# A change to a kernel

A Trainium2 kernel in raw Bass. Each change is traced through the code before it is run; then its result is given, and at the end why.

## The inputs

The reference program's inputs, by name, type and shape:

~~~text
x: float32 [3327, 128]
adj: float32 [3327, 3327]
L0_gnn_W: float32 [128, 128]
L0_gnn_b: float32 [128]
L1_gnn_Wq: float32 [1024, 128]
L1_gnn_Wk: float32 [1024, 128]
L1_gnn_Wv: float32 [1024, 128]
L1_gnn_Wo: float32 [128, 1024]
L2_gnn_W: float32 [128, 128]
L2_gnn_b: float32 [128]
L3_gnn_weight: float32 [128, 128]
L3_gnn_att_src: float32 [1, 128]
L3_gnn_att_dst: float32 [1, 128]
~~~

## The kernel

This version passes the check below. Parts that the changes do not touch are left out, as marked.

~~~python
from contextlib import ExitStack
import concourse.bass as bass
from concourse import mybir
F32 = mybir.dt.float32
F32R = mybir.dt.float32r
ALU = mybir.AluOpType
ACT = mybir.ActivationFunctionType
AX = mybir.AxisListType
P = 128
N = 3327
F = 128
BLOCKS = -(-N // P)
NP = BLOCKS * P
FULL = (BLOCKS - 1) * P
LAST = N - FULL
HALF = BLOCKS // 2
HEADS = 8
BATCHES = 128
QCOLS = HEADS * F
VG = HEADS + 1
SCALE = float(F) ** -0.5
EPS = 1e-5
BANK = 512
SPLITS = 2
PARTS = SPLITS * HEADS
KROWS = SPLITS * PARTS
SCORE_ROWS = KROWS + SPLITS
LOWER = P // 2
GROUPS = NP * P
VROWS = NP + 2
LOAD = 16
PART_BUFS = 4
EDGE_LOADS = 3
# ... lines 34 to 46 stand in the diff
    def __call__(self, ins):
        self.n += 1
        ins.then_inc(self.sem, 1)
        self.eng.wait_ge(self.sem, self.n)
class Memory:
    def __init__(self, nc, stack):
        self.nc, self.stack, self.used = nc, stack, []
        stack.callback(self.clear)
    def clear(self):
        if self.used:
            self.nc.clear_and_free_semaphores(self.used)
            self.nc.all_engine_barrier()
    def sb(self, name, shape, dt=F32):
        return self.stack.enter_context(self.nc.sbuf_tensor(name, list(shape), dt))
    def sem(self, name):
        self.used.append(self.nc.alloc_semaphore(name))
        return self.used[-1]
    def sems(self, name, n):
        return [self.sem(f"{name}{k}") for k in range(n)]
def bcast(ap, n):
    p, a = ap.shape
    return ap.unsqueeze(2).to_broadcast([p, a, n])
def inverse_root(nc, link, root, tmp, value):
    v = nc.vector
    link(v.reciprocal(root, root))
    link(v.tensor_tensor(tmp, root, root, ALU.mult))
    link(v.tensor_tensor(tmp, tmp, value, ALU.mult))
    link(v.tensor_scalar(tmp, tmp, -0.5, 1.5, ALU.mult, ALU.add))
    link(v.tensor_tensor(root, root, tmp, ALU.mult))
def layer_norm(nc, dve, link, x, sq, norm):
    v = nc.vector
    stat, tmp, rstd = norm.stat, norm.tmp, norm.rstd
    link(v.reduce_sum(stat[:, :], x[:, :, :], AX.X))
    link(v.tensor_scalar(stat[:, :], stat[:, :], 1.0 / F, None, ALU.mult))
# ... lines 81 to 86 left out
    v.tensor_tensor(x[:, :, :], x[:, :, :], bcast(rstd[:, :], F), ALU.mult).then_inc(norm.done, 1)
# ... lines 88 to 90 left out
class Norm:
    def __init__(self, mem, name):
        self.stat, self.tmp, self.rstd = (mem.sb(f"{name}_{x}", [P, BLOCKS]) for x in ("stat", "tmp", "rstd"))
        self.var_ready, self.root_ready, self.done = (mem.sem(f"{name}_{x}") for x in (
            "var_ready", "root_ready", "norm_done"))
def setup_phase(nc, keep, x_in, b0, b2, att_src, att_dst, o_rows):
    with ExitStack() as stack:
        mem = Memory(nc, stack)
        tail = mem.sb("o_tail", [VG, P])
        zeroed, ident_made, loaded = mem.sem("zeroed"), mem.sem("ident_made"), mem.sem("setup_loaded")
# ... lines 101 to 114 left out
        def _(sp):
            sp.dma_start(keep.bias0[:, :], b0.partition_broadcast(P)).then_inc(loaded, LOAD)
            sp.dma_start(keep.bias2[:, :], b2.partition_broadcast(P)).then_inc(loaded, LOAD)
            sp.dma_start(keep.att_src[:, :], att_src[0].partition_broadcast(P)).then_inc(loaded, LOAD)
            sp.dma_start(keep.att_dst[:, :], att_dst.rearrange("a f -> f a")).then_inc(loaded, LOAD)
            sp.wait_ge(zeroed, 2)
            sp.dma_start(keep.x[:, 0:BLOCKS - 1, :], x_in[0:FULL].rearrange("(i p) f -> p i f", p=P)
                         ).then_inc(loaded, LOAD)
            sp.dma_start(keep.x[0:LAST, BLOCKS - 1, :], x_in[FULL:N]).then_inc(loaded, LOAD)
            sp.dma_start(o_rows[:, N * P:NP * P], tail[:, :]).then_inc(loaded, LOAD)
            sp.wait_ge(loaded, 7 * LOAD)
def adjacency_phase(nc, keep, adj, adj_t):
    regular = adj[0:FULL].rearrange("(i p) m -> i p m", p=P)
    flat_t = adj_t.rearrange("i p j q -> i p (j q)")
    with ExitStack() as stack:
        mem = Memory(nc, stack)
# ... lines 131 to 134 left out
        loaded = mem.sems("adj_loaded", 2)
        padded, summed = mem.sem("adj_padded"), mem.sem("adj_summed")
        turned = mem.sems("half_turned", 2)
        copied = mem.sems("half_copied", 2)
        stored = mem.sems("adj_stored", 2)
# ... lines 140 to 142 left out
        def _(sp):
            def load(i, b):
                sp.dma_start(nat[b][:, 0:N], regular[i]).then_inc(loaded[b], LOAD)
# ... lines 146 to 148 left out
            def store(i, b):
                for h in range(2):
                    sp.wait_ge(copied[h], i + 1)
                sp.dma_start(flat_t[i], tr[b][:, :]).then_inc(stored[b], LOAD)
            load(0, 0)
            load(1, 1)
            with sp.Fori(0, BLOCKS // 2 - 2) as t:
                for b in range(2):
                    store(2 * t + b, b)
                    free(2 * t + b + 2)
                    load(2 * t + b + 2, b)
            store(BLOCKS - 4, 0)
            free(BLOCKS - 2)
            load(BLOCKS - 2, 0)
            store(BLOCKS - 3, 1)
            free(BLOCKS - 1)
            sp.wait_ge(padded, 3)
            sp.dma_start(nat[1][0:112, 0:N], adj[FULL:FULL + 112]).then_inc(loaded[1], LOAD)
            sp.dma_start(nat[1][112:LAST, 0:N], adj[FULL + 112:N]).then_inc(loaded[1], LOAD)
            store(BLOCKS - 2, 0)
            store(BLOCKS - 1, 1)
            for b in range(2):
                sp.wait_ge(stored[b], LOAD * BLOCKS // 2)
        @block.tensor
        def _(pe):
            def turn(i, b, loads):
                pe.wait_ge(loaded[b], loads)
                for h in range(2):
                    pe.wait_ge(copied[h], i)
                    for j in range(HALF * h, HALF * (h + 1)):
                        col = 2048 * h + P * (j - HALF * h)
                        ins = nc.tensor.transpose(keep.ps[:, col:col + P], nat[b][:, P * j:P * (j + 1)],
                                                  keep.ident[:, :])
                    ins.then_inc(turned[h], 1)
            pe.wait_ge(padded, 2)
            with pe.Fori(0, BLOCKS // 2 - 1) as t:
                for b in range(2):
                    turn(2 * t + b, b, (t + 1) * LOAD)
            turn(BLOCKS - 2, 0, BLOCKS // 2 * LOAD)
            turn(BLOCKS - 1, 1, (BLOCKS // 2 + 1) * LOAD)
        @block.scalar
        def _(act):
            with act.Fori(0, BLOCKS // 2) as t:
                for b in range(2):
                    act.wait_ge(stored[b], t * LOAD)
# ... lines 194 to 203 left out
        def _(dve):
            def row_sum(i, b, loads):
                dve.wait_ge(loaded[b], loads)
# ... lines 207 to 212 left out
            with dve.Fori(0, BLOCKS // 2 - 1) as t:
# ... lines 214 to 229 left out
def gcn_phase(nc, keep, adj_t, weight, deg, bias, inner):
# ... lines 231 to 233 left out
    with ExitStack() as stack:
        mem = Memory(nc, stack)
# ... lines 236 to 244 left out
        loaded, acc_ready = mem.sems(name + "loaded", 2), mem.sems(name + "acc_ready", 2)
        added, scaled, done = mem.sems(name + "added", 2), mem.sems(name + "scaled", 2), mem.sems(name + "done", 2)
        chain = mem.sem(name + "chain")
        ps = keep.ps
        w_col = NP
        acc = [ps[:, BANK * b:BANK * b + F] for b in range(2)]
        block = stack.enter_context(nc.Block())
        @block.sync
        def _(sp):
            sp.dma_start(w[:, :], weight).then_inc(w_loaded, LOAD)
            with sp.Fori(0, BLOCKS // 2) as t:
                for b in range(2):
                    sp.wait_ge(acc_ready[b], t)
                    sp.dma_start(tile[b][:, :, :].rearrange("p j q -> p (j q)"),
                                 flat_t[2 * t + b]).then_inc(loaded[b], LOAD)
        @block.tensor
        def _(pe):
# ... lines 262 to 270 left out
            for i in range(BLOCKS):
                ins = nc.tensor.matmul(ps[:, P * i:P * (i + 1)], x_t[:, i, :], rhs[:, :], start=True, stop=True)
            ins.then_inc(projected, 1)
            pe.wait_ge(z_ready, 1)
            with pe.Fori(0, BLOCKS // 2) as t:
                for b in range(2):
                    pe.wait_ge(loaded[b], (t + 1) * LOAD)
                    pe.wait_ge(added[b], t)
                    for j in range(BLOCKS):
                        ins = nc.tensor.matmul(acc[b], tile[b][:, j, :], z[:, j, :],
                                               start=j == 0, stop=j == BLOCKS - 1)
                    ins.then_inc(acc_ready[b], 1)
        @block.vector
        def _(dve):
# ... lines 285 to 300 left out
            with dve.Fori(0, BLOCKS // 2) as t:
# ... lines 302 to 324 left out
def projection_phase(nc, keep, weights, parts_of, norms_of, v_ext):
    with ExitStack() as stack:
        mem = Memory(nc, stack)
# ... lines 328 to 338 left out
        stored = mem.sems("qk_stored", PART_BUFS)
        v_projected, v_copied, v_stored = mem.sem("v_projected"), mem.sem("v_copied"), mem.sems("v_stored", 2)
        ps = keep.ps
        units = 2 * BLOCKS
        v_groups = [(r, min(r + BANK, NP)) for r in range(0, NP, BANK)]
        per_group = BANK // P
        def slot(u):
            return ps[:, QCOLS * (u % 3):QCOLS * (u % 3 + 1)]
        def part(b, s):
            return parts[b][:, s].rearrange("p h c -> p (h c)").bitcast(F32R)
        def v_bank(h, rows):
            at = BANK * (6 + h % 2)
# ... lines 351 to 357 left out
        def _(sp):
            for n, weight in enumerate(weights):
                sp.dma_start(w[:, n], weight.rearrange("(c h) f -> c h f", h=HEADS)).then_inc(w_loaded, LOAD)
            for u in range(units):
# ... lines 362 to 369 left out
                if g is not None:
                    begin, end = v_groups[g]
# ... lines 372 to 376 left out
                    sp.dma_start(v_ext[lower:P, begin + 1:end + 1], v_rows[g % 2][lower:P, 0:end - begin, :]
                                 ).then_inc(v_stored[g % 2], LOAD)
            for b in range(PART_BUFS):
                sp.wait_ge(stored[b], units // PART_BUFS * 2 * LOAD)
# ... lines 381 to 383 left out
        def _(pe):
            for i in range(BLOCKS):
                ins = nc.tensor.transpose(ps[:, P * i:P * (i + 1)], keep.x[:, i, :], keep.ident[:, :])
            ins.then_inc(x_turned, 1)
            pe.wait_ge(w_loaded, 3 * LOAD)
            pe.wait_ge(x_copied, 3)
            for n in range(3):
                for h in range(HEADS):
                    col = QCOLS * n + P * h
                    ins = nc.tensor.transpose(ps[:, col:col + P], w[:, n, h, :], keep.ident[:, :])
            ins.then_inc(w_turned, 1)
            pe.wait_ge(w_copied, 2)
            for u in range(units):
# ... lines 397 to 399 left out
                for c in range(0, QCOLS, BANK):
                    ins = nc.tensor.matmul(slot(u)[:, c:c + BANK], x_t[:, P * i:P * (i + 1)],
                                           w_t[:, u % 2, c // P:(c + BANK) // P, :].rearrange("p h c -> p (h c)"),
                                           start=True, stop=True)
                ins.then_inc(projected, 1)
                g = v_group_after(u)
                if g is not None:
                    begin, end = v_groups[g]
                    for h in range(HEADS):
                        if HEADS * g + h >= 2:
                            pe.wait_ge(v_copied, HEADS * g + h - 1)
                        nc.tensor.matmul(v_bank(h, end - begin), w_t[:, 2, h, :], x_t[:, begin:end],
                                         start=True, stop=True).then_inc(v_projected, 1)
        @block.scalar
        def _(act):
            act.wait_ge(x_turned, 1)
            nc.scalar.activation(x_t[:, 0:4 * BANK], ps[:, 0:4 * BANK], ACT.Copy).then_inc(x_copied, 1)
# ... lines 417 to 420 left out
            for u in range(units):
                b = u % PART_BUFS
                if u >= PART_BUFS:
                    act.wait_ge(stored[b], u // PART_BUFS * 2 * LOAD)
                act.wait_ge(projected, u + 1)
                nc.scalar.activation(part(b, 0), slot(u), ACT.Copy
# ... lines 427 to 429 left out
                nc.scalar.activation(square[u % 2][:, :, :].rearrange("p h c -> p (h c)"), slot(u), ACT.Square
                                     ).then_inc(squared, 1)
                g = v_group_after(u)
                if g is not None:
                    begin, end = v_groups[g]
                    if g >= 2:
                        act.wait_ge(v_stored[g % 2], 2 * LOAD * (g // 2))
                    for h in range(HEADS):
                        act.wait_ge(v_projected, HEADS * g + h + 1)
                        nc.scalar.activation(v_rows[g % 2][:, 0:end - begin, h], v_bank(h, end - begin), ACT.Copy
# ... lines 440 to 445 left out
        def _(dve):
# ... lines 447 to 449 left out
            v.tensor_copy(x_t[:, 4 * BANK:N], ps[:, 4 * BANK:N]).then_inc(x_copied, 1)
# ... lines 451 to 453 left out
            for u in range(units):
                b = u % PART_BUFS
                if u >= PART_BUFS:
                    dve.wait_ge(stored[b], u // PART_BUFS * 2 * LOAD)
                dve.wait_ge(rounded, u + 1)
                dve.wait_ge(squared, u + 1)
                v.tensor_tensor(part(b, 1), slot(u), part(b, 0), ALU.subtract).then_inc(rested, 1)
                v.reduce_sum(norm[b][:, :], square[u % 2][:, :, :].rearrange("p h c -> p c h"), AX.X
                             ).then_inc(normed, 1)
def by_batch(parts):
    return bass.AP(parts.tensor, 0, [[N, BATCHES], [GROUPS, PARTS], [1, NP]])
def load_k(sp, tile, row, k_d, sem):
    for a in range(SPLITS):
        sp.dma_start(tile[row + PARTS * a:row + PARTS * (a + 1), :], k_d).then_inc(sem, LOAD)
def load_q(sp, tile, row, n, q_d, sem):
    for a in range(KROWS // HEADS):
        s = a // SPLITS
        sp.dma_start(tile[row + HEADS * a:row + HEADS * (a + 1), 0:n], q_d[HEADS * s:HEADS * (s + 1)]).then_inc(sem, LOAD)
K_LOADS, Q_LOADS = SPLITS, KROWS // HEADS
def row_max_phase(nc, keep, adj, k_parts, q_parts, top):
    k_of, q_of = by_batch(k_parts), by_batch(q_parts)
    with ExitStack() as stack:
        mem = Memory(nc, stack)
        nat = mem.sb("max_nat", [P, NP])
        k_tile = [mem.sb(f"max_k{b}", [KROWS, NP]) for b in range(2)]
        q_tile = [mem.sb(f"max_q{b}", [KROWS, P]) for b in range(2)]
        junk = [mem.sb(f"max_junk{b}", [P, BANK]) for b in range(2)]
        segs = [mem.sb(f"max_segs{b}", [P, 8]) for b in range(2)]
        row_top = mem.sb("max_row_top", [P, BLOCKS, BATCHES])
        padded, loaded = mem.sem("max_padded"), mem.sems("max_loaded", 2)
        nat_loaded, nat_scaled = mem.sem("max_nat_loaded"), mem.sem("max_nat_scaled")
        scored, maxed = mem.sems("max_scored", 8), mem.sems("max_maxed", 8)
        topped, top_turned, top_copied = mem.sems("max_topped", 2), mem.sem("max_top_turned"), mem.sem("max_top_copied")
        ps = keep.ps
        pairs = BATCHES // 2
# ... lines 489 to 491 left out
        def _(sp):
            sp.wait_ge(padded, 1)
            with sp.Fori(0, BLOCKS) as i:
                for b in range(2):
                    sp.wait_ge(topped[b], i * pairs)
                sp.dma_start(nat[0:112, 0:N], adj[bass.ds(i * P, 112)]).then_inc(nat_loaded, LOAD)
                sp.dma_start(nat[112:127, 0:N], adj[bass.ds(i * P + 112, 15)]).then_inc(nat_loaded, LOAD)
                last_row = nc.s_assert_within(i * P + (P - 1) - i // (BLOCKS - 1), P - 1, N - 1,
                                              skip_runtime_bounds_check_because="i // 25 is 1 for the last i alone")
                sp.dma_start(nat[127:P, 0:N], adj[bass.ds(last_row, 1)]).then_inc(nat_loaded, LOAD)
                with sp.Fori(0, pairs) as t:
                    for b in range(2):
                        d = 2 * t + b
                        sp.wait_ge(topped[b], i * pairs + t)
                        load_k(sp, k_tile[b], 0, k_of[d], loaded[b])
                        load_q(sp, q_tile[b], 0, P, q_of[d, :, bass.ds(i * P, P)], loaded[b])
        @block.tensor
        def _(pe):
            with pe.Fori(0, BLOCKS) as i:
                with pe.Fori(0, pairs) as t:
                    for b in range(2):
                        pe.wait_ge(loaded[b], (i * pairs + t + 1) * ((K_LOADS + Q_LOADS) * LOAD))
                        for s, (j, n) in enumerate(blocks_of):
                            pe.wait_ge(maxed[s], i * BATCHES + 2 * t + b)
                            nc.tensor.matmul(ps[:, BANK * s:BANK * s + n * P], q_tile[b][:, :].bitcast(F32R),
                                             k_tile[b][:, P * j:P * (j + n)].bitcast(F32R),
                                             start=True, stop=True).then_inc(scored[s], 1)
            for b in range(2):
                pe.wait_ge(topped[b], BLOCKS * pairs)
            for i in range(BLOCKS):
                ins = nc.tensor.transpose(ps[:, P * i:P * (i + 1)], row_top[:, i, :], keep.ident[:, :])
            ins.then_inc(top_turned, 1)
# ... lines 524 to 527 left out
        def _(act):
            act.wait_ge(padded, 1)
            with act.Fori(0, BLOCKS) as i:
                act.wait_ge(nat_loaded, (i + 1) * (3 * LOAD))
                nc.scalar.activation(nat[:, :], nat[:, :], ACT.Copy, scale=2.0 / SCALE).then_inc(nat_scaled, 1)
        @block.vector
        def _(dve):
            v = nc.vector
            with dve.Fori(0, BLOCKS) as i:
                with dve.Fori(0, pairs) as t:
                    for b in range(2):
                        count = i * BATCHES + 2 * t + b
                        ready = count + 1
                        scaled = i + 1
                        for value in (count, ready, scaled):
                            dve.compute_val(value)
                        for s, (j, n) in enumerate(blocks_of):
# ... lines 545 to 548 left out
                            dve.wait_ge(scored[s], ready)
                            if s >= 2:
                                dve.wait_ge(maxed[s - 2], ready)
                            elif s < 2:
                                dve.wait_ge(maxed[6 + s], count)
                            v.tensor_tensor_reduce(
                                out=junk[s % 2][:, 0:cols], in0=ps[:, BANK * s:BANK * s + cols],
                                in1=nat[:, P * j:P * j + cols], scale=1.0, scalar=-3.0e38, op0=ALU.add,
                                op1=ALU.max, accum_out=segs[b][:, s:s + 1]).then_inc(maxed[s], 1)
                        for s in range(8):
                            dve.wait_ge(maxed[s], ready)
# ... lines 560 to 563 left out
def bound_phase(nc, keep, q_norms, k_norms, top, flag):
    with ExitStack() as stack:
        mem = Memory(nc, stack)
# ... lines 567 to 574 left out
        def _(sp):
            sp.dma_start(k_len[:, :], k_norms[0:BATCHES * N].rearrange("(d n) -> d n", n=N)).then_inc(k_loaded, LOAD)
            sp.dma_start(q_len[:, :], q_norms[0:BATCHES * N].rearrange("(d n) -> d n", n=N)).then_inc(q_loaded, LOAD)
# ... lines 578 to 600 left out
        @block.gpsimd
        def _(pool):
            pool.wait_ge(mosts, 2)
            nc.gpsimd.partition_all_reduce(all_most[:, :], most[:, :], P, bass.bass_isa.ReduceOp.max).then_inc(most_known, 1)
def shift_phase(nc, keep, top, q_shift):
    with ExitStack() as stack:
        mem = Memory(nc, stack)
        part = [mem.sb(f"s_part{s}", [P, NP]) for s in range(SPLITS)]
        rounded, rested, stored = mem.sem("s_rounded"), mem.sem("s_rested"), mem.sem("s_stored")
        block = stack.enter_context(nc.Block())
        @block.sync
        def _(sp):
            sp.wait_ge(rounded, 1)
            sp.dma_start(q_shift[0], part[0][:, :]).then_inc(stored, LOAD)
            sp.wait_ge(rested, 1)
            sp.dma_start(q_shift[1], part[1][:, :]).then_inc(stored, LOAD)
            sp.wait_ge(stored, SPLITS * LOAD)
        @block.vector
        def _(dve):
            v = nc.vector
            v.tensor_scalar(part[0][:, :].bitcast(F32R), top[:, :], -1.0, None, ALU.mult).then_inc(rounded, 1)
            dve.wait_ge(rounded, 1)
            v.scalar_tensor_tensor(out=part[1][:, :].bitcast(F32R), in0=top[:, :], scalar=-1.0,
                                   in1=part[0][:, :].bitcast(F32R), op0=ALU.mult, op1=ALU.subtract).then_inc(rested, 1)
def attention_phase(nc, keep, group, pool_blocks, adj_t, k_parts, q_parts, q_shift, v_ext, o_rows):
    first, chunks, nb = group
    width = nb * P
    acc_cols = nb * 32
    k_of, q_of = by_batch(k_parts), by_batch(q_parts)
    v_of = bass.AP(v_ext.tensor, VROWS * VG + (BATCHES - 1) * BLOCKS * VG,
                   [[(VROWS - BLOCKS) * VG, BATCHES], [VROWS * VG, P], [1, VG * BLOCKS]])
    o_of = bass.AP(o_rows.tensor, 0, [[N, BATCHES], [GROUPS, VG], [1, NP]])
    shift_of = q_shift.rearrange("s d n -> d s n")
# ... lines 634 to 639 stand in the diff
    pool_rank = [sum(by_pool[:j]) for j in range(BLOCKS)]
# ... lines 641 to 659 stand in the diff
        mem = Memory(nc, stack)
        adj_c = mem.sb(name + "adj", [P, BLOCKS, width])
# ... lines 662 to 682 stand in the diff
            b, j = divmod(k, BLOCKS)
            return (b * n_sets + set_of[j]) % ring
# ... lines 685 to 800 stand in the diff
                for k in range(units):
                    b, j = divmod(k, BLOCKS)
                    batch = (c * turns + t) * 2 + b
                    if by_pool[j]:
                        if factors and b == 0:
# ... lines 806 to 818 stand in the diff
                    turn(c, t, False)
        @block.gpsimd
        def _(pool):
            for b in range(2):
                nc.gpsimd.memset(k_tile[b][:, :], 1.0).then_inc(cleared, 1)
            if n_pool:
                with pool.Fori(0, chunks) as c:
                    with pool.Fori(0, turns) as t:
                        for k in range(units):
                            b, j = divmod(k, BLOCKS)
                            if by_pool[j]:
                                if b == 0:
                                    pool.wait_ge(factored, c * n_pool + (pool_rank[j] + 1))
                                pool.wait_ge(scores_exped, ((c * turns + t) * 2 + b) * n_pool + (pool_rank[j] + 1))
                                nc.gpsimd.tensor_tensor(flat(k), flat(k), adj_c[:, j, :],
                                                        ALU.mult).then_inc(multiplied, 1)
        @block.vector
        def _(dve):
            v = nc.vector
# ... lines 838 to 844 stand in the diff
                    for k in range(units):
                        b, j = divmod(k, BLOCKS)
                        batch = (c * turns + t) * 2 + b
# ... lines 848 to 862 stand in the diff
    with ExitStack() as stack:
        mem = Memory(nc, stack)
        w = mem.sb("wo", [P, P, HEADS])
        w_t = mem.sb("wo_t", [P, HEADS, F])
        o = [mem.sb(f"o_rows{b}", [P, VG, P]) for b in range(2)]
        inv = [mem.sb(f"o_inv{b}", [P, P]) for b in range(2)]
        o_t = [mem.sb(f"o_t{b}", [P, HEADS, P]) for b in range(2)]
        sq = mem.sb("wo_sq", [P, BLOCKS, F])
        norm = Norm(mem, "wo")
        w_loaded, w_turned, w_copied = mem.sem("wo_loaded"), mem.sem("wo_turned"), mem.sem("wo_copied")
        loaded, inverted, scaled = mem.sems("o_loaded", 2), mem.sems("o_inverted", 2), mem.sems("o_scaled", 2)
        turned, copied = mem.sems("o_turned", 2), mem.sems("o_copied", 2)
        projected, added = mem.sems("o_projected", 2), mem.sems("o_added", 2)
        chain = mem.sem("wo_chain")
        ps = keep.ps
        block = stack.enter_context(nc.Block())
        @block.sync
        def _(sp):
            sp.dma_start(w[:, :, :].rearrange("p c h -> p (c h)"), wo).then_inc(w_loaded, LOAD)
            with sp.Fori(0, BLOCKS // 2) as t:
                for b in range(2):
                    sp.wait_ge(turned[b], t)
                    sp.dma_start(o[b][:, :, :], rows[2 * t + b]).then_inc(loaded[b], LOAD)
        @block.tensor
        def _(pe):
            pe.wait_ge(w_loaded, LOAD)
            for h in range(HEADS):
                ins = nc.tensor.transpose(ps[:, P * h:P * (h + 1)], w[:, :, h], keep.ident[:, :])
            ins.then_inc(w_turned, 1)
            pe.wait_ge(w_copied, 1)
            with pe.Fori(0, BLOCKS // 2) as t:
                for b in range(2):
                    pe.wait_ge(scaled[b], t + 1)
                    pe.wait_ge(copied[b], t)
                    for h in range(HEADS):
                        at = QCOLS * b + P * h
                        ins = nc.tensor.transpose(ps[:, at:at + P], o[b][:, h, :], keep.ident[:, :])
                    ins.then_inc(turned[b], 1)
                for b in range(2):
                    pe.wait_ge(copied[b], t + 1)
                    pe.wait_ge(added[b], t)
                    at = BANK * (4 + b)
                    for h in range(HEADS):
                        ins = nc.tensor.matmul(ps[:, at:at + F], o_t[b][:, h, :], w_t[:, h, :],
                                               start=h == 0, stop=h == HEADS - 1)
                    ins.then_inc(projected[b], 1)
        @block.scalar
        def _(act):
            act.wait_ge(w_copied, 1)
            with act.Fori(0, BLOCKS // 2) as t:
# ... lines 913 to 919 left out
        def _(dve):
# ... lines 921 to 923 left out
            with dve.Fori(0, BLOCKS // 2) as t:
                for b in range(2):
                    dve.wait_ge(loaded[b], (t + 1) * LOAD)
# ... lines 927 to 931 left out
                for b in range(2):
                    x_i = x[:, bass.ds(2 * t + b, 1), :].rearrange("p a f -> p (a f)")
                    dve.wait_ge(projected[b], t + 1)
                    v.tensor_tensor(x_i, ps[:, BANK * (4 + b):BANK * (4 + b) + F], x_i, ALU.add).then_inc(added[b], 1)
            for b in range(2):
                dve.wait_ge(added[b], BLOCKS // 2)
            layer_norm(nc, dve, Chain(dve, chain), x, sq, norm)
def edge_phase(nc, keep, adj, weight, out):
    regular = adj[0:FULL].rearrange("(i p) m -> i p m", p=P)
    x = keep.x
    with ExitStack() as stack:
        mem = Memory(nc, stack)
# ... lines 944 to 953 left out
        both = [mem.sb(f"e_both{b}", [P, NP]) for b in range(2)]
        sq = both[0][:, :].rearrange("p (i f) -> p i f", f=F)
# ... lines 956 to 966 left out
        loaded = mem.sems("e_loaded", EDGE_LOADS)
# ... lines 968 to 973 left out
        ps = keep.ps
        w_ps = by_dst_ps = ps[:, 7 * BANK:7 * BANK + P]
        half = 4 * BANK
        rows_of = [P] * (BLOCKS - 1) + [LAST]
        block = stack.enter_context(nc.Block())
        @block.sync
        def _(sp):
            sp.dma_start(w[:, :], weight).then_inc(w_loaded, LOAD)
            for i in range(BLOCKS):
# ... lines 983 to 985 left out
                if i < BLOCKS - 1:
                    sp.dma_start(nat[b][:, 0:N], regular[i]).then_inc(loaded[b], LOAD)
                else:
                    sp.dma_start(nat[b][0:112, 0:N], adj[FULL:FULL + 112]).then_inc(loaded[b], LOAD)
                    sp.dma_start(nat[b][112:LAST, 0:N], adj[FULL + 112:N]).then_inc(loaded[b], LOAD)
            sp.wait_ge(norm.done, 1)
# ... lines 992 to 997 left out
        def _(pe):
            for i in range(BLOCKS):
                ins = nc.tensor.transpose(ps[:, P * i:P * (i + 1)], x[:, i, :], keep.ident[:, :])
            ins.then_inc(x_turned, 1)
# ... lines 1002 to 1007 left out
            for i in range(BLOCKS):
                ins = nc.tensor.matmul(ps[:, P * i:P * (i + 1)], x_t[:, P * i:P * (i + 1)], w_t[:, :],
                                       start=True, stop=True)
            ins.then_inc(h_done, 1)
            pe.wait_ge(w_copied, 2)
            pe.wait_ge(h_copied, 2)
            for at in range(0, NP, BANK):
                end = min(at + BANK, NP)
                ins = nc.tensor.matmul(ps[:, at:end], by_dst[:, :], x_t[:, at:end], start=True, stop=True)
            ins.then_inc(dst_done, 1)
            pe.wait_ge(dst_copied, 1)
            pe.wait_ge(padded, EDGE_LOADS + 2)
            for i in range(BLOCKS):
                rows, begin, end = rows_of[i], i == 0, i == BLOCKS - 1
                pe.wait_ge(tau_ready, i + 1)
                for lo, to in ((0, 7 * BANK - NP), (7 * BANK - NP, DEN_COLS)):
                    for g in range(4):
                        ins = nc.tensor.matmul(ps[32 * g:32 * (g + 1), NP + lo:NP + to], ones[0:rows, :],
                                               tau[i % 2][0:rows, DEN_COLS * g + lo:DEN_COLS * g + to],
                                               start=begin, stop=end, skip_group_check=True)
                ins.then_inc(summed, 1)
                pe.wait_ge(both_ready, i + 1)
                for at in range(0, NP, BANK):
                    to = min(at + BANK, NP)
                    ins = nc.tensor.matmul(ps[:, at:to], h[0:rows, i, :], both[i % 2][0:rows, at:to],
                                           start=begin and to < NP, stop=end, skip_group_check=True)
                ins.then_inc(weighed, 1)
            pe.wait_ge(z_copied, 2)
            pe.wait_ge(den_copied, 1)
            for i in range(BLOCKS):
                ins = nc.tensor.transpose(ps[:, P * i:P * (i + 1)], z_t[:, P * i:P * (i + 1)], keep.ident[:, :])
            ins.then_inc(z_turned, 1)
# ... lines 1040 to 1042 left out
            for k in range(rest // P):
                ins = nc.tensor.matmul(ps[:, NP + k + 1:NP + k + 2], den_of[:, P * k:P * (k + 1)], keep.ones[:, :],
                                       start=True, stop=True)
            ins.then_inc(den_turned, 1)
        @block.scalar
        def _(act):
            a = nc.scalar
            act.wait_ge(x_turned, 1)
            a.activation(x_t[:, 0:half], ps[:, 0:half], ACT.Copy).then_inc(x_copied, 1)
            act.wait_ge(h_done, 1)
            flat_h = h[:, :, :].rearrange("p i f -> p (i f)")
            a.activation(flat_h[:, 0:half], ps[:, 0:half], ACT.Copy).then_inc(h_copied, 1)
# ... lines 1055 to 1058 left out
            for i in range(BLOCKS):
# ... lines 1060 to 1063 left out
                a.activation(edge[i % 2][:, :], edge[i % 2][:, :], ACT.Exp, bias=low_src[:, i:i + 1],
                             scale=1.0 - LEAK).then_inc(exped, 1)
            act.wait_ge(weighed, BLOCKS)
            a.activation(z_t[:, 0:half], ps[:, 0:half], ACT.Copy).then_inc(z_copied, 1)
# ... lines 1068 to 1075 left out
        def _(dve):
# ... lines 1077 to 1080 left out
            v.tensor_copy(x_t[:, half:NP], ps[:, half:NP]).then_inc(x_copied, 1)
# ... lines 1082 to 1087 left out
            v.tensor_copy(flat_h[:, half:NP], ps[:, half:NP]).then_inc(h_copied, 1)
# ... lines 1089 to 1096 left out
            for i in range(BLOCKS):
                b, rows = i % 2, rows_of[i]
# ... lines 1099 to 1101 left out
                dve.wait_ge(loaded[i % EDGE_LOADS], loads[i % EDGE_LOADS])
# ... lines 1103 to 1108 left out
                v.tensor_tensor(both[b][0:rows, :], tau[b][0:rows, :], nat_i[0:rows, :], ALU.mult).then_inc(both_ready, 1)
# ... lines 1110 to 1115 left out
            v.tensor_copy(z_t[:, half:NP], ps[:, half:NP]).then_inc(z_copied, 1)
            v.tensor_copy(den_rows[:, :], ps[:, NP:8 * BANK]).then_inc(den_copied, 1)
            dve.wait_ge(den_turned, 1)
            turned = ps[:, NP:8 * BANK].rearrange("p (k c) -> p c k", c=P)[:, 0:P:32, :]
# ... lines 1120 to 1126 left out
class Kept:
    def __init__(self, mem):
        self.ps = mem.stack.enter_context(mem.nc.psum_tensor("ps", [P, 8 * BANK], F32))
# ... lines 1130 to 1170 left out
def kernel(**inputs):
# ... lines 1172 to 1176 left out
    for name in INPUTS:
        a = np.ascontiguousarray(inputs[name])
        arrays["in_" + name] = a
        args.append(nc.dram_tensor("in_" + name, a.shape, mybir.dt.from_np(a.dtype), kind="ExternalInput").ap())
    args.append(nc.dram_tensor("out", (N, F), F32, kind="ExternalOutput").ap())
# ... lines 1182 to 1184 left out
~~~

## The check

Each version is built for the chip and then run in the instruction-level simulator with its race detector on. The run must end, and the outputs must be finite and agree with the reference within bounds. A version can fail by a data race, a semaphore race, a deadlock, NaN or inf, wrong values, a read of memory that it has not written, or a refusal by the build. The simulator fills memory that was never written with NaN and refuses most reads of bytes that still belong to an earlier tile. The race detector takes semaphore waits and drains, with what follows from them, as order. Queue order serves between TensorE's matmuls and transposes, except in the row-tile case below; on another engine it does not order a compute instruction's write after an earlier compute instruction's read, whatever the distance. It also counts as data races, when nothing orders them, two engines on one PSUM bank and 32-partition quadrant, reads included; two matmuls from different row tiles of one tiling mode into one bank and quadrant; and two Pool instructions in which different Q7 cores both read or both write the same 16 partitions, the cores being counted from each operand's start partition. A wait on an engine's compute instruction covers its earlier compute instructions. Most reads of SBUF or PSUM bytes last written under another tensor's name are refused, padding included.

## Change 1, to the kernel above

~~~diff
--- before.py
+++ after.py
@@ -34,13 +34,14 @@
 DEN_COLS = 6 * P
 LEAK = 0.2
 CHUNK_GROUPS = ((0, 2, 7), (14, 2, 6))
-SBUFS = 3
+DVE_SLOTS = 2
 ADJ_PARTS = ((0, 7), (7, 13), (13, 19), (19, BLOCKS))
 FINISH_AT = 9
-POOL_LAG = 4
 HIGH, BOUND, ADJ_BOUND = 30.0, 40.0, 5.0
 ROUND = 1.0001
-POOL_BLOCKS = (1, 4, 7, 10, 13, 17, 20, 23)
+POOL_BLOCKS = (0, 3, 6, 9, 13, 16, 19, 22)
+SETS = ((1, 2), (4, 5), (7, 8), (10, 11, 12), (14, 15), (17, 18), (20, 21), (23, 24, 25))
+RING = 4
 class Chain:
     def __init__(self, eng, sem):
         self.eng, self.sem, self.n = eng, sem, 0
@@ -634,6 +635,7 @@
     name = f"a{first}_{len(pool_blocks)}_"
     turns = BATCHES // 2
     units = 2 * BLOCKS
+    pairs = chunks * turns
     by_pool = [j in pool_blocks for j in range(BLOCKS)]
     n_pool = len(pool_blocks)
     n_dve = BLOCKS - n_pool
@@ -641,19 +643,26 @@
     dve_rank = [j - pool_rank[j] for j in range(BLOCKS)]
     rows_of = [P] * (BLOCKS - 1) + [LAST]
     if n_pool:
-        alone = [(j,) for j in range(BLOCKS) if not any(abs(j - p) <= 1 for p in pool_blocks)]
-        sets = sorted([(p - 1, p + 1) for p in pool_blocks] + alone)
+        sets, ring, pool_slots = SETS, RING, 4
+        dve_ahead, pool_ahead, set_lag, pool_lag = 4, 1, 5, 7
     else:
-        sets = [(j, j + 1) for j in range(0, BLOCKS, 2)]
+        sets, ring, pool_slots = [(j, j + 1) for j in range(0, BLOCKS, 2)], 2, 0
+        dve_ahead, pool_ahead, set_lag, pool_lag = 2, 0, 0, 0
     n_sets = len(sets)
     part_of = [n for n, (begin, end) in enumerate(ADJ_PARTS) for _ in range(begin, end)]
     set_of = {j: n for n, js in enumerate(sets) for j in js}
-    ahead_by, ring, pool_slots = (4, 4, 4) if n_pool else (2, 2, 0)
+    set_size = [max(len(js) for js in sets[n::ring]) for n in range(ring)]
     def weighed_at(k):
         b, j = divmod(k, BLOCKS)
-        return b * BLOCKS + (min(j + POOL_LAG, BLOCKS - 1) if by_pool[j] else sets[set_of[j]][-1])
-    weigh_at = [[k for k in range(units) if weighed_at(k) == at] for at in range(units)]
-    first_weighed, *_, last_weighed = (k for ks in weigh_at[:BLOCKS] for k in ks)
+        return k + pool_lag if by_pool[j] else b * BLOCKS + sets[set_of[j]][-1] + set_lag
+    def scored_at(k):
+        return k - (pool_ahead if by_pool[k % BLOCKS] else dve_ahead)
+    score_at = [[k for k in range(2 * units) if scored_at(k) == at] for at in range(units)]
+    scored_first = sorted((k for k in range(BLOCKS) if scored_at(k) < 0), key=lambda k: (scored_at(k), k))
+    weigh_at = [[k for k in range(-units, units) if weighed_at(k) == at] for at in range(2 * units)]
+    in_order = [k for ks in weigh_at for k in ks if 0 <= k < BLOCKS]
+    first_weighed, last_weighed = in_order[0], in_order[-1]
+    first_scored = min(range(BLOCKS), key=lambda j: (scored_at(j), j))
     half = width // 2
     tiles = [(LOWER, BANK, half), (0, 0, 0)]
     with ExitStack() as stack:
@@ -662,21 +671,23 @@
         k_tile = [mem.sb(f"{name}k{b}", [P, NP]) for b in range(2)]
         q_tile = [mem.sb(f"{name}q{b}", [P, half]) for b in range(2)]
         v_tile = [mem.sb(f"{name}v{b}", [P, BLOCKS, VG]) for b in range(2)]
-        dve_ring = mem.sb(name + "probs", [P, ring, 2, nb, P])
+        dve_ring = [mem.sb(f"{name}probs{n}", [P, set_size[n], nb, P]) for n in range(ring)]
         pool_ring = [mem.sb(f"{name}pool_probs{b}", [P, nb, P]) for b in range(pool_slots)]
         o_tile = [mem.sb(f"{name}o{b}", [P, acc_cols]) for b in range(2)]
         adj_loaded = mem.sems(name + "adj_loaded", len(ADJ_PARTS))
-        loaded, cleared = mem.sems(name + "loaded", 2), mem.sem(name + "cleared")
-        factored, scores_ready, added, sums_exped, scores_exped, multiplied, batch_summed = (mem.sem(name + x) for x in (
-            "factored", "scores_ready", "added", "sums_exped", "scores_exped", "multiplied", "batch_summed"))
+        loaded, v_loaded, cleared = mem.sems(name + "loaded", 2), mem.sems(name + "v_loaded", 2), mem.sem(name + "cleared")
+        scores_ready = mem.sems(name + "scores_ready", 2)
+        factored, added, sums_exped, scores_exped, multiplied, batch_summed = (mem.sem(name + x) for x in (
+            "factored", "added", "sums_exped", "scores_exped", "multiplied", "batch_summed"))
         acc_read, stored = mem.sem(name + "acc_read"), mem.sem(name + "stored")
         ps = keep.ps
-        per_load = (len(tiles) * (K_LOADS + Q_LOADS + 1) + 1) * LOAD
+        per_load = len(tiles) * (K_LOADS + Q_LOADS + 1) * LOAD
         per_store = 4 * LOAD
-        acc = [ps[:, BANK * (2 * SBUFS + b):BANK * (2 * SBUFS + b) + acc_cols] for b in range(2)]
+        acc = [ps[:, BANK * (6 + b):BANK * (6 + b) + acc_cols] for b in range(2)]
+        def score_place(j):
+            return 2 * BANK * (DVE_SLOTS if by_pool[j] else dve_rank[j] % DVE_SLOTS)
         def score(j):
-            at = 2 * BANK * (j % SBUFS)
-            return ps[:, at:at + 2 * BANK].rearrange("p (b c) -> p b c", b=2)[:, :, 0:half]
+            return ps[:, score_place(j):score_place(j) + 2 * BANK].rearrange("p (b c) -> p b c", b=2)[:, :, 0:half]
         def halves(flat):
             return flat.rearrange("p (b c) -> p b c", b=2)
         def set_slot(k):
@@ -685,116 +696,138 @@
         def probs(k):
             b, j = divmod(k, BLOCKS)
             return pool_ring[(b * n_pool + pool_rank[j]) % pool_slots] if by_pool[j] else \
-                dve_ring[:, set_slot(k), sets[set_of[j]].index(j)]
+                dve_ring[set_slot(k)][:, sets[set_of[j]].index(j)]
         def flat(k):
             return probs(k)[:, :, :].rearrange("p i q -> p (i q)")
         block = stack.enter_context(nc.Block())
         @block.sync
         def _(sp):
-            def load(d, v_at, b, at):
+            def load(d, b, at):
                 for row, _, begin in tiles:
                     cols = bass.ds(at + begin, half)
                     load_k(sp, k_tile[b], row, k_of[d], loaded[b])
                     load_q(sp, q_tile[b], row, half, q_of[d, :, cols], loaded[b])
                     sp.dma_start(q_tile[b][row + KROWS:row + SCORE_ROWS, :], shift_of[d, :, cols]
                                  ).then_inc(loaded[b], LOAD)
-                sp.dma_start(v_tile[b][:, :, :].rearrange("p j h -> p (j h)"), v_of[v_at]).then_inc(loaded[b], LOAD)
+            def load_v(v_at, b):
+                sp.dma_start(v_tile[b][:, :, :].rearrange("p j h -> p (j h)"), v_of[v_at]).then_inc(v_loaded[b], LOAD)
             def load_adj(c, part):
                 begin, end = ADJ_PARTS[part]
                 for i in range(nb):
                     sp.dma_start(adj_c[:, begin:end, P * i:P * (i + 1)],
                                  adj_t[first + c * nb + i][:, begin:end, :]).then_inc(adj_loaded[part], LOAD)
+            def all_scored(batches):
+                sp.wait_ge(scores_ready[False], batches * n_dve)
+                if n_pool:
+                    sp.wait_ge(scores_ready[True], batches * n_pool)
             def store(ready, d, b, at):
                 sp.wait_ge(acc_read, ready)
                 for g in range(4):
                     sp.dma_start(o_of[d, :, bass.ds(at + acc_cols * g, acc_cols)], o_tile[b][32 * g:32 * g + VG, :]
                                  ).then_inc(stored, LOAD)
             sp.wait_ge(cleared, 3)
-            with sp.Fori(0, chunks) as c:
+            at = first * P
+            load_adj(0, 0)
+            load(0, 0, at)
+            load_v(BATCHES - 1, 0)
+            for part in range(1, len(ADJ_PARTS)):
+                load_adj(0, part)
+            load(1, 1, at)
+            load_v(BATCHES - 2, 1)
+            for c in range(chunks):
                 at = (first + c * nb) * P
                 done = c * BATCHES
-                stores = done * per_store
-                for value in (at, done, stores, done * n_dve, done * n_pool):
-                    sp.compute_val(value)
-                sp.wait_ge(added, done * n_dve)
-                sp.wait_ge(multiplied, done * n_pool)
-                load_adj(c, 0)
-                sp.wait_ge(batch_summed, done)
-                sp.wait_ge(stored, stores)
-                load(0, BATCHES - 1, 0, at)
-                for part in range(1, len(ADJ_PARTS)):
-                    load_adj(c, part)
-                load(1, BATCHES - 2, 1, at)
                 with sp.Fori(0, turns - 1) as t:
                     for b in range(2):
                         d = 2 * t + b
-                        stores, used, ready = (done + d) * per_store, done + d + 1, done + c + d + 2
+                        stores, used, ready = (done + d) * per_store, done + d + 1, done + d + 2
                         v_at = (BATCHES - 3 - b) - 2 * t
-                        for value in (stores, used, ready, v_at):
+                        for value in (stores, used, ready, used * n_dve, used * n_pool, v_at):
                             sp.compute_val(value)
                         sp.wait_ge(stored, stores)
+                        all_scored(used)
+                        load(d + 2, b, at)
                         sp.wait_ge(batch_summed, used)
-                        load(d + 2, v_at, b, at)
+                        load_v(v_at, b)
                         store(ready, d, b, at)
-                for b in range(2):
-                    d = BATCHES - 2 + b
-                    stores, ready = (done + d) * per_store, done + c + d + 2
-                    for value in (stores, ready):
-                        sp.compute_val(value)
-                    sp.wait_ge(stored, stores)
-                    store(ready, d, b, at)
+                done = (c + 1) * BATCHES
+                more = c + 1 < chunks
+                then = at + width
+                if more:
+                    all_scored(done - 1)
+                    load(0, 0, then)
+                    sp.wait_ge(batch_summed, done - 1)
+                    load_v(BATCHES - 1, 0)
+                    for part, (begin, end) in enumerate(ADJ_PARTS):
+                        sp.wait_ge(added, (done - 1) * n_dve + dve_rank[end - 1] + (not by_pool[end - 1]))
+                        if n_pool:
+                            sp.wait_ge(multiplied, (done - 1) * n_pool + pool_rank[end - 1] + by_pool[end - 1])
+                        load_adj(c + 1, part)
+                sp.wait_ge(stored, (done - 2) * per_store)
+                store(done, BATCHES - 2, 0, at)
+                if more:
+                    all_scored(done)
+                    load(1, 1, then)
+                    sp.wait_ge(batch_summed, done)
+                    load_v(BATCHES - 2, 1)
+                sp.wait_ge(stored, (done - 1) * per_store)
+                store(done + 1, BATCHES - 1, 1, at)
             sp.wait_ge(stored, chunks * BATCHES * per_store)
         @block.tensor
         def _(pe):
-            def scores(k, batch):
-                b, j = k // BLOCKS, k % BLOCKS
-                before, of = (j - SBUFS, b) if j >= SBUFS else (BLOCKS - 1 - (BLOCKS - 1 - j) % SBUFS, b - 1)
-                if of >= 0:
-                    if by_pool[before]:
-                        pe.wait_ge(scores_exped, (batch + of) * n_pool + (pool_rank[before] + 1))
-                    else:
-                        pe.wait_ge(added, (batch + of) * n_dve + (dve_rank[before] + 1))
-                slot, kt, qt = 2 * BANK * (j % SBUFS), k_tile[b % 2], q_tile[b % 2]
+            def scores(k, batch, pair, begun):
+                of, j = divmod(k, BLOCKS)
+                b = of % 2
+                if j == first_scored:
+                    pe.wait_ge(loaded[b], (pair + of // 2 + 1) * per_load)
+                if by_pool[j]:
+                    if begun or of or pool_rank[j]:
+                        pe.wait_ge(scores_exped, (batch + of) * n_pool + pool_rank[j])
+                elif begun or of or dve_rank[j] >= DVE_SLOTS:
+                    pe.wait_ge(added, (batch + of) * n_dve + (dve_rank[j] + 1 - DVE_SLOTS))
+                place = score_place(j)
                 for row, bank, _ in tiles:
-                    ins = nc.tensor.matmul(ps[:, slot + bank:slot + bank + half],
-                                           kt[row:row + SCORE_ROWS, P * j:P * (j + 1)].bitcast(F32R),
-                                           qt[row:row + SCORE_ROWS, :].bitcast(F32R),
+                    ins = nc.tensor.matmul(ps[:, place + bank:place + bank + half],
+                                           k_tile[b][row:row + SCORE_ROWS, P * j:P * (j + 1)].bitcast(F32R),
+                                           q_tile[b][row:row + SCORE_ROWS, :].bitcast(F32R),
                                            start=True, stop=True)
-                ins.then_inc(scores_ready, 1)
-            def weigh(k, batch, c):
-                b, j = divmod(k, BLOCKS)
+                ins.then_inc(scores_ready[by_pool[j]], 1)
+            def weigh(k, batch, pair):
+                of, j = divmod(k, BLOCKS)
+                b = of % 2
                 if by_pool[j]:
-                    pe.wait_ge(multiplied, (batch + b) * n_pool + (pool_rank[j] + 1))
+                    pe.wait_ge(multiplied, (batch + of) * n_pool + (pool_rank[j] + 1))
                 else:
-                    pe.wait_ge(sums_exped, (batch + b) * n_sets + (set_of[j] + 1))
+                    pe.wait_ge(sums_exped, (batch + of) * n_sets + (set_of[j] + 1))
                 if j == first_weighed:
-                    pe.wait_ge(acc_read, batch + c + b)
-                p = flat(k)[0:rows_of[j], :]
+                    pe.wait_ge(v_loaded[b], (pair + of // 2 + 1) * LOAD)
+                    pe.wait_ge(acc_read, batch + of)
+                p = flat(k % units)[0:rows_of[j], :]
                 for g in range(4):
                     ins = nc.tensor.matmul(acc[b][32 * g:32 * g + VG, :], v_tile[b][0:rows_of[j], j, :],
                                            p[:, acc_cols * g:acc_cols * (g + 1)],
                                            start=j == first_weighed, stop=j == last_weighed)
                 if j == last_weighed:
                     ins.then_inc(batch_summed, 1)
-            def turn(batch, pair, c, final):
+            def turn(pair, begun, final):
+                batch = pair * 2
                 for k in range(units):
-                    ahead = k + ahead_by
-                    if ahead < units or not final:
-                        if ahead == BLOCKS:
-                            pe.wait_ge(loaded[1], (pair + 1) * per_load)
-                        if ahead == units:
-                            pe.wait_ge(loaded[0], (pair + 2) * per_load)
-                        scores(ahead, batch)
+                    for u in score_at[k]:
+                        if u < units or not final:
+                            scores(u, batch, pair, begun)
                     for u in weigh_at[k]:
-                        weigh(u, batch, c)
+                        if begun or u >= 0:
+                            weigh(u, batch, pair)
             pe.wait_ge(cleared, 3)
-            with pe.Fori(0, chunks) as c:
-                pe.wait_ge(loaded[0], (c * turns + 1) * per_load)
-                for k in range(ahead_by):
-                    scores(k, c * BATCHES)
-                with pe.Fori(0, turns - 1) as t:
-                    turn((c * turns + t) * 2, c * turns + t, c, False)
-                turn(c * BATCHES + (BATCHES - 2), c * turns + (turns - 1), c, True)
+            for k in scored_first:
+                scores(k, 0, 0, False)
+            turn(0, False, False)
+            with pe.Fori(1, pairs - 1) as pair:
+                turn(pair, True, False)
+            turn(pairs - 1, True, True)
+            for left in weigh_at[units:]:
+                for u in left:
+                    weigh(u, 2 * (pairs - 1), pairs - 1)
         @block.scalar
         def _(act):
             def turn(c, t, factors):
@@ -806,13 +839,13 @@
                             act.wait_ge(adj_loaded[part_of[j]], (c + 1) * (nb * LOAD))
                             nc.scalar.activation(adj_c[:, j, :], adj_c[:, j, :], ACT.Exp, scale=2.0
                                                  ).then_inc(factored, 1)
-                        act.wait_ge(scores_ready, batch * BLOCKS + (j + 1))
+                        act.wait_ge(scores_ready[True], batch * n_pool + (pool_rank[j] + 1))
                         nc.scalar.activation(halves(flat(k)), score(j), ACT.Exp,
                                              scale=SCALE).then_inc(scores_exped, 1)
                     elif j == sets[set_of[j]][-1]:
                         act.wait_ge(added, batch * n_dve + (dve_rank[j] + 1))
-                        both = dve_ring[:, set_slot(k), 0:len(sets[set_of[j]])].rearrange("p s i q -> p (s i q)")
-                        nc.scalar.activation(both, both, ACT.Exp, scale=2.0).then_inc(sums_exped, 1)
+                        sums = dve_ring[set_slot(k)][:, 0:len(sets[set_of[j]])].rearrange("p s i q -> p (s i q)")
+                        nc.scalar.activation(sums, sums, ACT.Exp, scale=2.0).then_inc(sums_exped, 1)
             with act.Fori(0, chunks) as c:
                 turn(c, 0, True)
                 with act.Fori(1, turns) as t:
@@ -838,7 +871,7 @@
             def finish(b, batch):
                 dve.wait_ge(batch_summed, batch)
                 v.tensor_copy(o_tile[b][:, :], acc[b]).then_inc(acc_read, 1)
-            v.memset(ps[:, BANK * 2 * SBUFS:], 1.0).then_inc(cleared, 1)
+            v.memset(ps[:, BANK * 6:], 1.0).then_inc(cleared, 1)
             dve.wait_ge(cleared, 3)
             with dve.Fori(0, chunks) as c:
                 with dve.Fori(0, turns) as t:
@@ -848,15 +881,15 @@
                         if b == 0 and (j == 0 or part_of[j] > part_of[j - 1]):
                             dve.wait_ge(adj_loaded[part_of[j]], (c + 1) * (nb * LOAD))
                         if not by_pool[j]:
-                            dve.wait_ge(scores_ready, batch * BLOCKS + (j + 1))
+                            dve.wait_ge(scores_ready[False], batch * n_dve + (dve_rank[j] + 1))
                             v.scalar_tensor_tensor(
                                 out=halves(flat(k)), in0=score(j), scalar=SCALE / 2, in1=halves(adj_c[:, j, :]),
                                 op0=ALU.mult, op1=ALU.add
                             ).then_inc(added, 1)
                         if j == FINISH_AT:
                             finish(1 - b, batch)
-                dve.wait_ge(stored, ((c + 1) * BATCHES - 2) * per_store)
-                finish(1, (c + 1) * BATCHES)
+            dve.wait_ge(stored, (chunks * BATCHES - 2) * per_store)
+            finish(1, chunks * BATCHES)
 def output_phase(nc, keep, wo, o_rows):
     x = keep.x
     rows = o_rows.rearrange("h (i r c) -> i r h c", r=P, c=P)
~~~

### Trace

1. Hunks in order.
- Constants: `DVE_SLOTS = 2`, a new `POOL_BLOCKS`, `SETS`, `RING = 4`; `SBUFS` and `POOL_LAG` go.
- Schedule tables: `scored_at`, `weighed_at`, `score_at`, `weigh_at`, `first_scored`, `first_weighed`.
- Buffers: `dve_ring` is now four tensors; `v_loaded` is split from `loaded`; `scores_ready` becomes two semaphores; score slots sit in banks 0-3 (DVE) and 4-5 (pool), with `acc` in 6 and 7.
- SP: k/q loads are gated by `all_scored`, v loads by `batch_summed`; the chunk loop is unrolled in Python and the next chunk's loads are moved ahead of the last stores.
- PE: one pipeline over `pairs`, with no drain between chunks.
- ACT: waits use `scores_ready[True]`; ring indexing changes.
- DVE: waits use `scores_ready[False]`; the `stored` wait and last `finish` move from each chunk's end to the phase's end.

2. Sizes. With nb=7, one block of probs is 7*128*4 = 3584 B. `set_size` is 2,2,2,3, so the ring holds 9 blocks against 8 before: growth of 3584 B. The phase's own tensors are adj 93184, k 26624, q 3584, v 1872, ring 32256, pool 14336, o 1792, in all 173648 B. The Trainium skill's SBUF page gives about 208 KiB usable. The tensors in `Kept` are left out; `keep.x` adds 13312. The printed sum is well below the limit.

3. Score order. `scored_at` is j-4 for DVE blocks and j-1 for pool blocks. `scored_first` is 1, 2, 0 (at -3, -2, -1), so `first_scored` is 1, which carries the `loaded` wait. Unit 53 (j=1 of the next pair) comes at step 49, 54 at 50, 52 at 51. Its wait is (pair + 1 + 1)*per_load, which is correct. A final turn skips u >= 52, and those units were already scored by the turn before. No unit is lost.

4. PSUM slots. A DVE block of rank r waits for `added` >= 18*batch + r - 1, meaning rank r-2 has been read. 18 is even, so parity holds across batches. A pool block waits for all earlier pool exps, as a single slot needs. Are two row tiles ever in one bank? Row 64 always writes place+512 and row 0 always place+0, so no.

5. Weigh order. Step 7: 0,1,2; step 10: 3,4,5; 13: 6,7,8; 16: 9; 17: 10,11,12; 20: 13,14,15; 23: 16,17,18; 26: 19,20,21; 29: 22; 30: 23,24,25. So `first_weighed` is 0 and `last_weighed` is 25, and the next batch begins at 33. Negative units in a turn (k=-3 at step 4) give of=-1, b=1 and `flat(49)`, the right slots. The tail `weigh_at[52:]` covers units 45 to 51. All 26 blocks enter each sum.

6. Ring reuse. DVE rewrites a slot after `scores_ready[False]`, and PE's earlier weigh must precede that score. Set 4 is scored from step 10, set 0 weighed at 7; set 5: 13 against 10; set 6: 16 against 13; set 7: 19 against 17; next set 0: 23 against 20; next set 3: 32 against 30. Pool slots: 13 is scored at 12, 0 weighed at 7; 35 at 34, 22 weighed at 29. A wait on a PE instruction covers its earlier ones, so these close. The all-DVE variant has the same slot arithmetic (13 sets, ring 2): set n+2 is scored from j+2, while set n is weighed at j+1. That closes too.

7. k, q, v and adjacency overwrites. `all_scored(d+1)` covers every matmul reading batch d's k and q. `load_v` follows `batch_summed` >= d+1. For adjacency part 0 (end 7), SP waits for `added` (done-1)*18+4 and `multiplied` (done-1)*8+3: blocks 1,2,4,5 and 0,3,6. These are the exact readers. Closed.

8. Accumulator. At batch n, j=9, `finish(1 - b, batch)` waits for `batch_summed` >= n, copies batch n-1 and raises `acc_read` to n+1. PE's first weigh of batch n waits for `acc_read` >= n, hence batch n-2 has been copied. Batch 1 waits for 1, past the dummy copy of bank 7. SP's ready = d+2 matches. The final `finish` gives chunks*128+1, matching `store(done + 1, ...)`. Closed.

9. Deadlock around the chunk boundary. PE needs batch 128's k/q at step 49 of pair 63; SP loads them after `all_scored(127)`, batches 0 to 126, which PE has already scored. SP then waits for batch 127's adds, whose scores PE can issue. Batch 129's load waits for `all_scored(128)`, met before PE needs it. No cycle.

10. `o_tile` overwrites. At batch n, `finish` writes `o_tile[(n-1)%2]`, last read by the four stores of batch n-3. What orders that write after those stores? DVE has no `stored` wait in its loop. The order comes through SP: iteration d waits `sp.wait_ge(stored, stores)` with d*per_store, then issues `load(d + 2, b, at)`; PE scores batch d+2, and DVE waits for those scores before j=9. So with n = d+2, `finish` at n has stored >= (n-2)*per_store, meaning stores through n-3. Inside a chunk this closes exactly.

11. The boundary, n=128. The last loop iteration, d=125, waits for stored >= 125*per_store (stores 0..124), loads batch 127 and issues batch 125's stores from `o_tile[1]`. Next comes `if more:` with `all_scored(done - 1)` and `load(0, 0, then)`, which is batch 128. The needed wait is stored >= 126*per_store. It stands only later: `sp.wait_ge(stored, (done - 2) * per_store)`, after `load(0, 0, then)`, `load_v` and all `load_adj(c + 1, part)`. DVE at batch 128, j=9, depends on batch 128's scores, adjacency parts 0 and 1, and `batch_summed` >= 128. Batch 127's k/q and v were loaded before batch 125's stores were issued. None of these depends on batch 125's stores completing. Then `v.tensor_copy(o_tile[1][:, :], acc[1])` writes what they read.

12. Could another edge cover it? The adjacency loads DVE awaits were issued on the SP queue after the stores. The Trainium skill's DMA page says completion is not FIFO per issuing engine and names the completion semaphore as the order an author has, so that is no cover. `acc_read` orders the stores' start, not their end. The old DVE wait `((c+1)*BATCHES-2)*per_store` at each chunk's end was exactly 126*per_store for c=0; now it stands once, after both chunks. The DVE lines of this loop are all printed, so no hidden wait remains.

13. n=129 has the same form: `load(1, 1, then)` precedes `sp.wait_ge(stored, (done - 1) * per_store)`, so `finish` at batch 129 writes `o_tile[0]` with batch 126's stores known only as issued. For n=130 the loop's wait of 128*per_store restores the order. Values would probably be right on most timings, since the stores have about a batch to finish, but a detector that counts only semaphore waits sees a DMA read and a DVE write unordered.

14. Weighing. Tables, PSUM slots, rings and loads close. The one open place is the overwrite of `o_tile[1]` at the first chunk boundary (batch 128), then `o_tile[0]` at 129. Both groups have chunks=2, so it is met on every run. The forecast is a data race in SBUF between a store's read and DVE's write. The remaining doubt is whether the detector credits the later SP DMA completions.

Verdict before the run: it fails with a data race (chance of passing: 14 in 100).

### Result

The version passed the check. It also gave the right result on a Trainium2 chip.

## Why change 1 passed

A near version read memory that it had not written, or went out of bounds:

~~~text
RuntimeError: Attempt to read data for sbuf tensor a14_8_q0 (id: 96) accessed memory that's potentially conflicting with
  - v_rows1 (line 61, 
~~~

From that version to this one:

~~~diff
--- before.py
+++ after.py
@@ -659,5 +659,5 @@
         return k - (pool_ahead if by_pool[k % BLOCKS] else dve_ahead)
     score_at = [[k for k in range(2 * units) if scored_at(k) == at] for at in range(units)]
-    scored_first = [k for k in range(BLOCKS) if scored_at(k) < 0]
+    scored_first = sorted((k for k in range(BLOCKS) if scored_at(k) < 0), key=lambda k: (scored_at(k), k))
     weigh_at = [[k for k in range(-units, units) if weighed_at(k) == at] for at in range(2 * units)]
     in_order = [k for ks in weigh_at for k in ks if 0 <= k < BLOCKS]
~~~

The first score of the phase is the easiest place to break. With block 0 a pool block, `scored_at` gives 1, 2, 0 the steps -3, -2, -1, so `first_scored` is 1. Only that unit runs `pe.wait_ge(loaded[b], ...)`, and `pe.wait_ge(cleared, 3)` before it covers memsets of `k_tile` and PSUM, not `q_tile`. `scored_first = sorted(..., key=lambda k: (scored_at(k), k))` issues 1 first, so every prologue matmul follows the load. Later pairs keep the same order through `score_at`: units 53, 54, 52 at steps 49, 50, 51.

The near version lists 0, 1, 2. `scores(0, ...)` then reads `q_tile[0]` with no wait. The message names `a14_8_q0`, which is that tile in the group with `first` 14, whose bytes still belong to `v_rows1` of the projection phase. `k_tile` was memset, so it is likely for that reason that q is the tensor named. Why the group with `first` 0 is not the one named is not shown by the message. The rule, that most reads of bytes last written under another name are refused, comes from the check.

The remaining reuse closes by the printed waits, except the `o_tile` edge at the chunk boundary, where the run reported nothing.

The trace in hindsight. The forecast drawn in steps 12 to 14 was wrong. Step 13 says "a detector that counts only semaphore waits sees a DMA read and a DVE write unordered". How the detector treats DMAs issued by one engine was assumed. The printed facts stand: the wait `sp.wait_ge(stored, (done - 2) * per_store)` follows `load(0, 0, then)` and the adjacency loads, and the DVE loop has no `stored` wait. DVE does wait for loads that SP issued after batch 125's stores. It is likely that the detector credits that issue order; no message shows it. Step 12 is false where it concludes "so that is no cover". The hazard is DVE's write against the stores' read of `o_tile`. The Trainium skill's DMA page says that within one queue of one SDMA engine, once a later descriptor completes, an earlier one has finished reading, though perhaps not writing. The adjacency loads DVE awaits span 128 partitions on both sides, so by that page they run on all 16 engines, behind the stores on the same SP queue. Their full count therefore covers the stores' reads. The second case, `o_tile[0]` at batch 129, is covered in the same way by `load(1, 1, then)`, which SP issues after batch 126's stores and whose full count PE awaits before the scores of batch 129.

Step 3 found the order 1, 2, 0 and the one wait on `loaded`, but did not say that reading `q_tile` depends on the sort. Its sentence that in a final turn the units u >= 52 "were already scored by the turn before" is false: they would belong to a pair after the last, which does not exist. What the turn before has scored is units 0, 1 and 2 of the final turn, so no unit is lost. The other counts hold on recount.

To carry over. When one unit carries the load wait for a reordered prologue, check that the issue list is sorted by the same key that picks that unit. Do not turn a missing DMA completion wait into a forecast without a printed rule on how the detector orders DMAs of one queue.
